# A change to a kernel

A Trainium2 kernel in raw Bass. Each change is traced through the code before it is run; then its result is given, and at the end why.

## The inputs

The reference program's inputs, by name, type and shape:

~~~text
x: float32 [4, 1024, 256]
ctx_768: float32 [4, 64, 192]
L0_xattn_Wq1: float32 [256, 1024]
L0_xattn_Wk1: float32 [256, 1024]
L0_xattn_Wv1: float32 [256, 1024]
L0_xattn_Wo1: float32 [1024, 256]
L0_xattn_bo1: float32 [256]
L0_xattn_Wq2: float32 [256, 1024]
L0_xattn_Wk2: float32 [192, 1024]
L0_xattn_Wv2: float32 [192, 1024]
L0_xattn_Wo2: float32 [1024, 256]
L0_xattn_bo2: float32 [256]
L0_xattn_Wp: float32 [256, 2048]
L0_xattn_bp: float32 [2048]
L0_xattn_W2: float32 [1024, 256]
L0_xattn_b2: float32 [256]
L0_xattn_g1: float32 [256]
L0_xattn_be1: float32 [256]
L0_xattn_g2: float32 [256]
L0_xattn_be2: float32 [256]
L0_xattn_g3: float32 [256]
L0_xattn_be3: float32 [256]
~~~

## The kernel

This version passes the check below. Parts that the changes do not touch are left out, as marked.

~~~python
from collections import namedtuple
from contextlib import ExitStack
import concourse.bass as bass
from concourse import mybir
from concourse.alu_op_type import AluOpType as ALU
F32 = mybir.dt.float32
F32R = mybir.dt.float32r
ACT = mybir.ActivationFunctionType
AX = mybir.AxisListType
PART = 128
# ... lines 11 to 25 stand in the diff
class Waits:
    def __init__(self, engine):
        self.engine, self.seen = engine, {}
    def wait_ge(self, semaphore, value):
        if self.seen.get(semaphore.name, 0) < value:
            self.engine.wait_ge(semaphore, value)
            self.seen[semaphore.name] = value
def numbered(keys):
    return {key: i + 1 for i, key in enumerate(keys)}
def block_kernel(nc, x, ctx, Wq1, Wk1, Wv1, Wo1, bo1, Wq2, Wk2, Wv2, Wo2, bo2, Wp, bp, W2, b2,
                 g1, be1, g2, be2, g3, be3, out):
    B, N, DIM = x.shape
    M, CD = ctx.shape[1:]
    INNER = Wq1.shape[1]
# ... lines 40 to 45 left out
    KT = DIM // PART
    PAIRS = HEADS // 2
    TILES = N // PART
    CHUNKS = N // BANK
    TPC = BANK // PART
    FT = FF // PART
    CREST = CD - PART
# ... lines 53 to 57 left out
    PRING = PAIRS + 1
# ... lines 59 to 64 left out
    with stack:
# ... lines 66 to 69 left out
        def overlay(*specs):
            with ExitStack() as scope:
                return [scope.enter_context(nc.sbuf_tensor(n, [PART, *shape], dt)) for n, shape, dt in specs]
# ... lines 73 to 75 left out
        cols = sb("cols", [PART, 6, KT])
        bp_col = sb("bp_col", [PART, 2 * FT])
        rows = sb("rows", [PART, 3, DIM])
        xres = sb("xres", [PART, 2, TILES, DIM])
# ... lines 80 to 82 left out
        mv1 = sb("mv1", [PART, TILES, 2])
# ... lines 84 to 86 left out
        rs1 = sb("rs1", [PART, TILES])
# ... lines 88 to 94 left out
        (oT, pT, vT, acc, qk1, sums, qk0, shift, maxima, raw_qk, wqk, raw_v, wv, wo1) = overlay(
# ... lines 96 to 102 left out
            ("shift", [BANK], F32R),
# ... lines 104 to 106 left out
            ("raw_v", [KT, BANK], F32),
            ("wv", [2, KT, BANK], F32R),
            ("wo1", [PAIRS, DIM], F32R))
        qk = (qk0, qk1)
        _, *places = overlay(("oT_kept", [PRING, N], F32),
                             *((f"oT_part{n}", [PAIRS, PART], F32R) for n in range(4)))
        oT_parts = (places[0:2], places[2:4])
        wo1_hi = wv[:, :, :, :].rearrange("p w k n -> p (w k n)")
        _, wo1_in = overlay(
# ... lines 116 to 123 stand in the diff
            ("keys2", [B, KT, INNER], F32),
            ("kv2", [2, PAIRS, B * M], F32),
            ("wo2", [PAIRS, DIM], F32),
            ("ctx_sb", [2, CD], F32),
            ("ctxT", [2, B, M], F32))
        (values2,) = overlay(("values2", [B // 2, PAIRS, 2, DIM], F32))
        QF = 2 * FF // 4
        (wp0, wp1, wp2, wp3, _, crossB, valuesB_lo, turned_lo0, turned_lo1, w2, _, turned_lo2, _, valuesA, valuesA_lo, _,
         crossA, probs0, probs1, probs2, nmax2, lsum2, rsum2, _, turned0, turned1, turned2, valuesB) = overlay(
            *((f"wp{q}", [2, KT, 2, QF // 2], F32R) for q in range(4)),
            ("oT_rest", [N], F32),
            ("crossB", [2, KT, INNER], F32R),
# ... lines 136 to 151 left out
        (wp0_in, wp1_in, wp2_in, wp3_in, _, w2_in) = overlay(
            *((f"wp{q}_in", [2, KT, 2, QF // 2], F32) for q in range(4)), ("before_w2", [9 * N], F32),
            ("w2_in", [2, FT, DIM], F32))
# ... lines 155 to 158 left out
        (_, uT0, _, uT1, _, gate, _, u_full) = overlay(
            ("wp_kept", [9 * N], F32),
            ("uT0", [2, FT, BANK], F32R),
            ("w2_kept", [7 * N], F32),
            ("uT1", [2, FT, BANK], F32R),
            ("crossA_kept", [N], F32),
# ... lines 165 to 172 left out
        banks = {"S0a": SC[0][:, 0:BANK], "S0b": SC[0][:, BANK:], "S1a": SC[1][:, 0:BANK],
                 "S1b": SC[1][:, BANK:], "T0": FS[:, 0:BANK], "T1": FS[:, BANK:], "PV": PX[:, 0:BANK], "PJ": PX[:, BANK:]}
# ... lines 175 to 180 left out
        x_loaded = (s.x_loaded0, s.x_loaded1)
        wkv2_loaded = (s.wkv2_loaded0, s.wkv2_loaded1, s.wkv2_loaded2, s.wkv2_loaded3)
# ... lines 183 to 185 left out
        ORDER = [0, B - 1, *range(1, B - 1)]
        FORDER = [(i + NCH // 2) % NCH for i in range(NCH)]
        TURNS = [(norm, i) for norm in (1, 2, 3) for i in range(NCH)]
        turn_of = {key: i for i, key in enumerate(TURNS)}
        ROWS_A = [(norm, i) for norm, i in TURNS if norm == 1 and i >= CHUNKS or norm == 2 and i < CHUNKS]
        rows_of_a, rows_of_v = numbered(ROWS_A), numbered(key for key in TURNS if key not in ROWS_A)
        def full_by_a(key, k):
            return key[0] == 1 and key[1] < CHUNKS or k == 0 and (key not in ROWS_A or key[1] % 2)
        full_a = numbered((key, k) for key in TURNS for k in range(KT) if full_by_a(key, k))
        full_v = numbered((key, k) for key in TURNS for k in range(KT) if not full_by_a(key, k))
        stat_of = numbered(
            [(1, t) for t in range(TILES)]
            + [key for b in range(B - 1) for key in
               [(2, TILES * (b - 1) + t) for t in range(TILES) if b] + [(1, TILES * (b + 1) + t) for t in range(TILES)]]
# ... lines 200 to 208 stand in the diff
                    else (s.ln_rows, TPC * rows_of_v[key]))
        def turned_by(key, k=KT - 1):
            return KT * turn_of[key] + k + 1
# ... lines 212 to 215 left out
        def weights_of(P):
            c = (P % PAIRS) * PART
            return slice(c, c + PART)
        CTX_BANKS = ("S0a", "S0b", "S1a", "S1b", "PV", "PJ")
        TURN_BANKS = ("T0", "T1", "PV", "PJ")
        WQ2_BANKS = ("PV", "PJ", "S0a", "S0b")
# ... lines 222 to 257 left out
        def _(e):
            need = Waits(e)
            free = dict.fromkeys(banks, ((s.const, 0),))
            def bank_free(*names):
                for name in names:
                    for semaphore, value in free[name]:
                        need.wait_ge(semaphore, value)
            def turn_half(key, k, bank):
                need.wait_ge(*rows_there(key))
                need.wait_ge(s.const, 3)
                bank_free(bank)
                for j in range(TPC):
                    last = e.transpose(banks[bank][:, j * PART:(j + 1) * PART],
                                       xn[:, j, k * PART:(k + 1) * PART], ident[:, :])
                last.then_inc(s.ln_turned, 1)
                free[bank] = ((s.hT_lo, turned_by(key, k)),)
            def turn_norm(key, through=("T0", "T1")):
                for k, bank in enumerate(through):
                    turn_half(key, k, bank)
            def normed(key):
                need.wait_ge(s.hT_hi, turned_by(key))
                need.wait_ge(s.hT_lo, turned_by(key))
            def rouse(n):
                need.wait_ge(s.const, 1)
                for _ in range(n):
                    e.matmul(banks["S1b"][0:DH, 0:DH], ones[:, :], ones[:, :], start=True, stop=True)
            def context_turn():
                for a in range(2):
                    for k, rows_k in ((0, PART), (1, CREST)):
                        bank = TURN_BANKS[2 * a + k]
                        need.wait_ge(s.ctx_loaded, 16)
                        need.wait_ge(s.const, 3)
# ... lines 290 to 308 stand in the diff
                        bank = WQ2_BANKS[2 * k + h]
                        need.wait_ge(s.wq2_loaded, 16)
                        bank_free(bank)
                        for j in range(4):
                            p = 4 * h + j
                            last = e.transpose(banks[bank][:, j * PART:(j + 1) * PART],
                                               wq2[:, k, p * PART:(p + 1) * PART], ident[:, :])
                        last.then_inc(s.wq2_turned, 1)
                        free[bank] = ((s.wq2T_in_v if h else s.wq2T_in, k + 1),)
# ... lines 318 to 324 stand in the diff
                        r = slice(head * DH, (head + 1) * DH)
                        last = e.matmul(banks[bank][:, k * B * M:(k + 1) * B * M], wq2T[r, p, k * PART:(k + 1) * PART],
                                        kv2[r, 0, p, :], start=True, stop=True)
                last.then_inc(s.keys2_product, 1)
                for semaphore, bank in zip((s.keys2_v, s.keys2_a), fold_banks(p)):
                    free[bank] = ((semaphore, p + 1),)
            def fold_values(n):
                half, b2 = divmod(n, B // 2)
                need.wait_ge(s.wo2_loaded, 16)
# ... lines 334 to 340 stand in the diff
                                        wo2[r, p, :], start=True, stop=True)
                last.then_inc(s.values2_product, 1)
                for head, bank in enumerate(fold_banks(n % 2)):
                    free[bank] = ((s.values2_a, 2 * n + head + 1),)
            def project_qk(P, u, bank="PJ"):
                kind, c = (1 if u < 2 else 0), u % 2
                need.wait_ge(s.wqk_split, 2 * (P + 1))
                normed((1, P // PAIRS * CHUNKS + c))
                bank_free(bank)
                for i, (w, h) in enumerate(TERMS):
                    for k in range(KT):
                        last = e.matmul(banks[bank], wqk[:, P % 2, w, kind, k, :],
                                        hT[:, h, k, c * BANK:(c + 1) * BANK],
                                        start=(i == k == 0), stop=(i == 2 and k == KT - 1))
                last.then_inc(s.qk_projected, 1)
                free[bank] = ((s.split_lo, qk_of[P, u]),)
            def project_v(D, jt, bank="PJ"):
                need.wait_ge(s.wv_split, 2 * (D + 1))
# ... lines 359 to 366 left out
            def first_score(C, t, half, head):
                P, c = C // CHUNKS, C % CHUNKS
                bank = PASS_BANKS[head][half]
                need.wait_ge(s.split_hi, qk_of[P, 2 + c])
                need.wait_ge(s.split_hi, qk_of[P, half])
# ... lines 372 to 379 left out
            def turn_max(C, bank):
                need.wait_ge(s.max_in, C + 1)
                need.wait_ge(s.const, 3)
# ... lines 383 to 385 left out
            def score(R, part, head):
# ... lines 387 to 389 left out
                if part < len(TERMS):
                    for u in (2 + c, jt // TPC):
                        need.wait_ge(s.split_hi, qk_of[P, u])
# ... lines 393 to 398 left out
                else:
                    need.wait_ge(s.shift_in, C + 1)
                    need.wait_ge(s.const, 8)
                    e.matmul(bank, pick[r, :], shift[r, :], start=False, stop=True).then_inc(s.scored, 1)
                    free[f"S{R % 2}" + "ab"[head]] = ((s.exponential, R + 1),)
            def attend(R):
                C, jt = R // TILES, R % TILES
                D, p = C // (4 * CHUNKS), C // CHUNKS % 4
                need.wait_ge(s.v_copied, TILES * D + jt + 1)
                need.wait_ge(s.exponential, R + 1)
# ... lines 409 to 418 left out
            def sum_keys(C, bank="PJ"):
                need.wait_ge(s.probs_added, (TILES - 1) * (C + 1))
                need.wait_ge(s.const, 5)
# ... lines 422 to 427 left out
            def sum_two(C, bank):
                need.wait_ge(s.probs_added, (TILES - 1) * (C + 2))
                need.wait_ge(s.const, 5)
# ... lines 431 to 473 left out
            def score2(i):
                j, half_n = i // TILES, i // TPC % 2
                for half in range(2):
# ... lines 477 to 479 left out
                    if j:
                        need.wait_ge(s.keys2_lo, KT * j)
# ... lines 482 to 492 left out
            def turn2(i):
                for half in range(2):
                    bank = f"T{half}"
                    need.wait_ge(s.scaled2, i + 1)
# ... lines 497 to 518 left out
            def ffn_up(c, f, halves=(1, 0)):
                i = c * FT + f
                q, o = f * 4 // FT, f % (FT // 4) * PART
                for which in halves:
                    bank = ("S0", "S1")[f % 2] + "ba"[which]
                    normed((3, c))
                    need.wait_ge(s.ffn_split, 4 * (q + 1))
# ... lines 526 to 532 left out
                    free[bank] = ((s.gelu if which else s.gated, i + 1),)
            def ffn_down(c, j):
                bank = ("PV", "PJ")[j % 2]
                need.wait_ge(s.u_hi, FT * (c + 1))
                need.wait_ge(s.u_lo, FT * (c + 1))
                need.wait_ge(s.ffn_split, 16)
                bank_free(bank)
                for i, (o, h) in enumerate(TERMS):
                    for f in range(FT):
                        last = e.matmul(banks[bank][:, 0:DIM], uT[c % 2][:, o, f, j * PART:(j + 1) * PART],
                                        w2[:, h, f, :], start=(i == f == 0), stop=(i == 2 and f == FT - 1))
                last.then_inc(s.down_product, 1)
                free[bank] = ((s.y_added, TPC * c + j + 1),)
# ... lines 546 to 559 stand in the diff
                for head in range(2):
                    first_score(*next_part(0, n), head)
# ... lines 562 to 567 stand in the diff
                for jt in range(TILES):
                    for part in range(len(TERMS) + 1):
                        for head in range(2):
                            score(TILES * C + jt, part, head)
# ... lines 572 to 574 left out
                if C == NC - 1:
                    sum_keys(C - 1, "T0")
                elif C and C % 2 == 0:
                    sum_two(C - 2, "T0")
# ... lines 579 to 600 left out
            for c in range(NCH + 1):
                for f in range(FT):
                    if c < NCH:
                        ffn_up(c, f, (1, 0) if c or f else (0,))
                    if f == 5 and c + 1 < NCH:
                        turn_norm((3, c + 1))
# ... lines 607 to 609 left out
        def _(e):
            need = Waits(e)
            def ln_stats(src, mv_of, key):
                n, slot = stat_of[key], key[1] % TILES
                need.wait_ge(s.ln_agg, n - TILES if n > TILES else 0)
                e.bn_stats(stats[:, slot, :], src).then_inc(s.ln_stats, 1)
# ... lines 616 to 622 stand in the diff
                e.reciprocal(rs, sd[:, 0:rs.shape[-1]]).then_inc(s.ln_rstd, 1)
            def negate_means(mv, b):
                need.wait_ge(s.ln_turned, KT * CHUNKS * b)
                e.tensor_scalar(negmean[:, :], mv, -1.0, None, ALU.mult).then_inc(s.ln_negated, 1)
            def ln_rows(key, root, src, mv, rs, slots=range(TPC)):
                need.wait_ge(s.ln_rstd, root)
                need.wait_ge(s.ln_turned, KT * turn_of[key])
                for j in slots:
                    e.tensor_scalar(xn[:, j, :], src(j), mv[:, j, 0:1], rs[:, j:j + 1],
# ... lines 632 to 638 stand in the diff
                ln_rows((2, i), root2[i], lambda j: xf[:, i % 4, j, :], mv2[:, t0:t0 + TPC], rs2[:, t0:t0 + TPC], slots)
            def norm3(i, slots=range(TPC)):
                t0 = TPC * FORDER[i]
                need.wait_ge(xf_loaded[i % 4], 16 * xf_loads(NCH + i))
                ln_rows((3, i), root_of[3, int(t0 >= NT - TILES)], lambda j: xf[:, i % 4, j, :], mv3[:, t0:t0 + TPC],
                        rs3[:, t0:t0 + TPC], slots)
            def turn_half(key, k, bank):
# ... lines 646 to 652 stand in the diff
                    need.wait_ge(s.hT_full_v, full_v[key, k])
                else:
                    need.wait_ge(s.hT_full, full_a[key, k])
                e.tensor_tensor(lo, banks[bank], hi.bitcast(F32), ALU.subtract).then_inc(s.hT_lo, 1)
            def turn_norm(key, through=("T0", "T1")):
                for k, bank in enumerate(through):
                    turn_half(key, k, bank)
            def context_turn():
                bpt = PART // M
                for a in range(2):
                    for k, rows_k in ((0, PART), (1, CREST)):
                        need.wait_ge(s.ctx_turned, 2 * a + k + 1)
                        e.tensor_copy(ctxT[0:rows_k, k, a * bpt:(a + 1) * bpt, :],
                                      banks[TURN_BANKS[2 * a + k]][0:rows_k, 0:PART].rearrange("p (b m) -> p b m", b=bpt)
                                      ).then_inc(s.ctx_copied, 1)
            def fold_keys(p):
                need.wait_ge(s.keys2_product, p + 1)
                need.wait_ge(s.ctx_product, 2 * PAIRS)
# ... lines 671 to 678 left out
            def split_qk(P, u, bank="PJ"):
                kind, c = (1 if u < 2 else 0), u % 2
                span = slice(c * BANK, (c + 1) * BANK)
                need.wait_ge(s.split_hi, qk_of[P, u])
                hi, lo = (qk[P % 2][:, 2 * kind + w, span] for w in range(2))
                e.scalar_tensor_tensor(lo, banks[bank], SCALE if kind == 0 else 1.0, hi.bitcast(F32),
                                       ALU.mult, ALU.subtract).then_inc(s.split_lo, 1)
# ... lines 686 to 690 left out
            def gather_max(C):
                need.wait_ge(s.row_max, passed(C, TPC - 1, CHUNKS - 1, 1))
                need.wait_ge(s.max_turned, C)
                need.wait_ge(s.const, 8)
                e.tensor_reduce(maxima[:, :].rearrange("p (h n) -> p h n", h=2)[:, :, 0:TPC], nmax[:, :, :, :], AX.X,
                                ALU.min).then_inc(s.max_in, 1)
            def make_shift(C, bank):
                need.wait_ge(s.max_turned, C + 1)
                need.wait_ge(s.mask_made, 1)
                need.wait_ge(s.scored, 2 * TILES * C)
                e.tensor_tensor(shift[:, :].rearrange("p (t n) -> p t n", t=TPC),
                                banks[bank][:, 0:PART].unsqueeze(1).to_broadcast([PART, TPC, PART]),
                                mask[:, :].unsqueeze(2).to_broadcast([PART, TPC, PART]), ALU.mult).then_inc(s.shift_in, 1)
            def invert_sums(C, halves=(0, 1)):
                part = slice(halves[0] * BANK // 2, (halves[-1] + 1) * BANK // 2)
                need.wait_ge(s.sum_copied, C + 1)
                e.reciprocal(sums[:, C % 2, part], sums[:, C % 2, part]).then_inc(s.sum_inverse, len(halves))
# ... lines 708 to 711 left out
            def out1(b, t, bank="PJ"):
                need.wait_ge(s.out1_product, TILES * b + t + 1)
                need.wait_ge(s.bias_added, bias_of[1, TILES * b + t])
# ... lines 715 to 734 left out
            def soften2(i):
# ... lines 736 to 739 left out
                need.wait_ge(s.scaled2, max(i - 1, 0))
# ... lines 741 to 765 left out
            def out2(i):
                need.wait_ge(s.out2_product, i + 1)
                need.wait_ge(s.bias_added, bias_of[2, i])
                rows_of = xf[:, i // TPC % 4, i % TPC, :]
                e.tensor_tensor(rows_of, banks[("PJ", "PV")[i % 2]][:, 0:DIM], rows_of, ALU.add
                                ).then_inc(s.x2_added, 1)
# ... lines 772 to 785 left out
                                ALU.subtract).then_inc(s.u_lo, 1)
            def ffn_down(c, j):
                need.wait_ge(s.down_product, TPC * c + j + 1)
# ... lines 789 to 815 stand in the diff
                b, n = divmod(C, BC)
                if C + 1 < NC:
                    for i in range(TILES):
# ... lines 819 to 871 left out
            for c in range(NCH + 1):
                for f in range(FT):
# ... lines 874 to 877 left out
                    if f == 5 and c + 1 < NCH:
                        turn_norm((3, c + 1))
# ... lines 880 to 882 left out
        def _(e):
            need = Waits(e)
            def ln_root(var, root, stat):
                need.wait_ge(s.ln_agg, stat_of[stat])
                need.wait_ge(s.const, 4)
# ... lines 888 to 894 stand in the diff
                for j in range(TPC):
                    e.activation(xn[:, j, :], src(j), ACT.Identity, bias=negmean[:, t0 + j:t0 + j + 1]
                                 ).then_inc(s.ln_centred, 1)
                for j in range(TPC):
                    need.wait_ge(s.ln_centred, n + j + 1)
                    e.activation(xn[:, j, :], xn[:, j, :], ACT.Copy, scale=rs[:, t0 + j:t0 + j + 1]
                                 ).then_inc(s.ln_rows_a, 1)
            def norm1(i):
                b, t0 = i // CHUNKS, i % CHUNKS * TPC
                norm_rows((1, i), lambda j: xres[:, b % 2, t0 + j, :], rs1, t0)
            def norm2(i):
                t0 = TPC * i
# ... lines 907 to 921 left out
                elif norm == 3:
                    need.wait_ge(s.up_product, 2 * FT * (i - 1))
            def turn_half(key, k, bank):
# ... lines 925 to 931 stand in the diff
                if (key, k) in full_a:
                    need.wait_ge(s.hT_hi, turned_by(key, k))
                    e.activation(banks[bank], banks[bank], ACT.Identity, bias=b, scale=g).then_inc(s.hT_full, 1)
# ... lines 935 to 943 stand in the diff
                    e.copy(wq2T[:, 0:4, k * PART:(k + 1) * PART],
                           banks[WQ2_BANKS[2 * k]].rearrange("p (j n) -> p j n", j=4)).then_inc(s.wq2T_in, 1)
            def fold_keys(p):
                need.wait_ge(s.keys2_product, p + 1)
                need.wait_ge(s.ctx_product, 2 * PAIRS)
                e.activation(keys2[:, :, :, p * PART + DH:(p + 1) * PART],
                             banks[fold_banks(p)[1]].rearrange("p (k b m) -> p b k m", k=KT, b=B), ACT.Copy, scale=SCALE
                             ).then_inc(s.keys2_a, 1)
            def fold_values(n):
                half, b2 = divmod(n, B // 2)
                need.wait_ge(s.values2_product, n + 1)
                need.wait_ge(s.keys2_product, PAIRS)
                for head, bank in enumerate(fold_banks(n % 2)):
                    e.copy(values2[:, b2, 2 * half:2 * half + 2, head, :],
                           banks[bank].rearrange("p (o n) -> p o n", o=2)).then_inc(s.values2_a, 1)
            def split_qk(P, u, bank="PJ"):
                kind, c = (1 if u < 2 else 0), u % 2
                need.wait_ge(s.qk_projected, qk_of[P, u])
                if P >= 2:
                    need.wait_ge(s.scored, 4 * TILES * (P - 1))
                e.activation(qk[P % 2][:, 2 * kind, c * BANK:(c + 1) * BANK], banks[bank], ACT.Copy,
                             scale=SCALE if kind == 0 else 1.0).then_inc(s.split_hi, 1)
            def copy_v(D, jt, bank="PJ"):
# ... lines 967 to 971 left out
                e.copy(vT[:, v_slot(D, jt), :], banks[bank]).then_inc(s.v_copied, 1)
            def exponential(R):
# ... lines 974 to 976 left out
                if R >= TILES:
                    need.wait_ge(s.attended, R - TILES + 1)
                    need.wait_ge(s.probs_added, (TILES - 1) * (R // TILES - 1) + max(jt, 1))
                e.activation(pT[:, jt].rearrange("p h n -> p (h n)"), SC[R % 2][:, :], ACT.Exp
                             ).then_inc(s.exponential, 1)
            def write_oT(C):
# ... lines 983 to 990 left out
                e.copy(oT[:, P % PRING, c * BANK:(c + 1) * BANK], banks["S0a" if C + 1 < NC else "PV"]).then_inc(s.oT_written, 1)
            def split_wo1(q):
                need.wait_ge(s.wo1_loaded, 16)
                need.wait_ge(s.values2_stored, 16)
                e.copy(wo1_made[:, 2 * q:2 * q + 2, :], wo1_in[:, 2 * q:2 * q + 2, :]).then_inc(s.wo1_made_a, 1)
            def split_oT(C, b, t):
                j = t % TPC
                need.wait_ge(s.oT_scaled, BC * (b + 1) - (1 if t < TPC else 0))
                if j < 2:
                    need.wait_ge(s.attended, TILES * C + 2 * j + 1)
                    need.wait_ge(s.probs_added, (TILES - 1) * C + max(2 * j, 1))
# ... lines 1002 to 1006 left out
            def copy_sums(C, bank="PJ"):
                need.wait_ge(s.summed, summed_by(C))
                need.wait_ge(s.oT_scaled, C - 1)
                e.copy(sums[:, C % 2, :], banks[bank]).then_inc(s.sum_copied, 1)
            def copy_two(C, bank):
                need.wait_ge(s.summed, summed_by(C))
                for o in range(2):
# ... lines 1014 to 1018 left out
                    last.then_inc(s.sum_copied, 1)
# ... lines 1020 to 1027 left out
            def split_keys(j, k):
                hi, lo = (keys_hl[j % 2][:, w, k, :] for w in range(2))
                need.wait_ge(s.keys2_loaded, 16 * (j + 1))
                e.copy(hi, lo.bitcast(F32)).then_inc(s.keys2_hi, 1)
            def split_values(j, half):
# ... lines 1033 to 1036 left out
                e.copy(hi, lo.bitcast(F32)).then_inc(s.values2_hi, 1)
            def exponential2(i):
# ... lines 1039 to 1051 left out
                e.activation(probs[i % 3][:, BANK:], probs[i % 3][:, BANK:], ACT.Exp).then_inc(s.exp2, 1)
# ... lines 1053 to 1058 left out
            def ffn_up(c, f):
# ... lines 1060 to 1066 left out
                need.wait_ge(s.gated, i + 1)
                need.wait_ge(s.down_product, TPC * (c - 1) if c >= 2 else 0)
                e.copy(uT[c % 2][:, 0, f, :], u_full[:, i % 3, :]).then_inc(s.u_hi, 1)
            def fetch_table(function, n):
# ... lines 1071 to 1087 stand in the diff
            for i in range(TILES):
# ... lines 1089 to 1094 stand in the diff
                b, n = divmod(C, BC)
                norm_chunk = norm1 if b + 1 < B else norm2
                for jt in range(TILES):
                    exponential(TILES * C + jt)
                if n == BC - 7 and b + 1 < B:
                    ln_root(mv1[:, :, 1], (1, b + 1), (1, TILES * (b + 2) - 1))
                if n == BC - 7 and b + 1 == B:
                    ln_root(mv2[:, 0:NT - TILES, 1], (2, 0), (2, NT - TILES - 1))
# ... lines 1103 to 1149 left out
        def _(e):
# ... lines 1151 to 1155 left out
            def split_wqk(P):
                flat = "p i k n -> p (i k n)"
                need.wait_ge(s.wqk_loaded, 32 * (P + 1))
# ... lines 1159 to 1161 left out
            def split_wv(D):
                flat = "p k n -> p (k n)"
                need.wait_ge(s.wv_loaded, 16 * (D + 1))
# ... lines 1165 to 1168 left out
            def add_bias1(i):
                b, t0 = i // CHUNKS, i % CHUNKS * TPC
                for t in range(t0, t0 + TPC):
                    need.wait_ge(*rows_there((1, i)))
                    need.wait_ge(s.rows_loaded, 48)
                    e.tensor_tensor(xres[:, b % 2, t, :], xres[:, b % 2, t, :], rows[:, 0, :], ALU.add
                                    ).then_inc(s.bias_added, 1)
            def add_bias2(i, slots):
                for j in slots:
                    need.wait_ge(*rows_there((2, i)))
                    e.tensor_tensor(xf[:, i % 4, j, :], xf[:, i % 4, j, :], rows[:, 1, :], ALU.add
                                    ).then_inc(s.bias_added, 1)
            def add_bias3(i):
                need.wait_ge(*rows_there((3, i)))
                need.wait_ge(s.rows_loaded, 48)
                e.tensor_tensor(xf[:, i % 4], xf[:, i % 4], rows[:, 2:3, :].to_broadcast([PART, TPC, DIM]), ALU.add
                                ).then_inc(s.bias3_added, 1)
            def add_probs(R):
                C, jt = R // TILES, R % TILES
                total = acc[:, C % ARING]
                need.wait_ge(s.exponential, R + 1)
                if jt == 1:
                    need.wait_ge(s.summed, summed_by(C - ARING) if C >= ARING else 0)
                    e.tensor_tensor(total, pT[:, jt - 1], pT[:, jt], ALU.add).then_inc(s.probs_added, 1)
                else:
                    need.wait_ge(s.probs_added, (TILES - 1) * C + jt - 1)
                    e.tensor_tensor(total, total, pT[:, jt], ALU.add).then_inc(s.probs_added, 1)
            def scale_oT(C):
                there = oT[:, C // CHUNKS % PRING, C % CHUNKS * BANK:(C % CHUNKS + 1) * BANK]
                need.wait_ge(s.sum_inverse, 2 * (C + 1))
                need.wait_ge(s.oT_written, C + 1)
                e.tensor_tensor(there, there, sums[:, C % 2, :], ALU.mult).then_inc(s.oT_scaled, 1)
            def split_oT(C, b, t):
# ... lines 1202 to 1204 left out
                if j < 2:
                    need.wait_ge(s.attended, TILES * C + 2 * j + 2)
                    need.wait_ge(s.probs_added, (TILES - 1) * C + 2 * j + 1)
# ... lines 1208 to 1213 left out
            def scale2(i):
                P3 = probs[i % 3][:, :].rearrange("p (h m) -> p h m", h=HEADS)
                need.wait_ge(s.soft_inverse, i + 1)
                e.tensor_tensor(P3, P3, rsum2[:, i % 2, :].unsqueeze(2).to_broadcast([PART, HEADS, M]), ALU.mult
                                ).then_inc(s.scaled2, 1)
            def split_keys(j, k, half):
# ... lines 1220 to 1222 left out
                if half:
                    last.then_inc(s.keys2_lo, 1)
# ... lines 1225 to 1228 left out
            def split_ffn(n):
# ... lines 1230 to 1232 left out
                if n % 2:
                    part = slice(q * f4, (q + 1) * f4)
                    split_weights(w2_in[:, 1, part], w2[:, 0, part], w2[:, 1, part], s.ffn_split, n)
                else:
                    split_weights(wp_in[q][:, 1], wp[q][:, 0], wp[q][:, 1], s.ffn_split, n)
            FFN_SPLITS = [i for i in range(TILES + 6, NT) if i % TILES in (6, 7, 0)]
            e.memset(ones[:, :], 1.0).then_inc(s.const, 1)
            e.memset(ident[:, :], 0.0).then_inc(s.const, 1)
            need.wait_ge(s.const, 2)
            e.affine_select(out=ident[:, :], in_=ident[:, :], compare_op=ALU.not_equal, fill=1.0, base=0,
                            pattern=[[-1, PART]], channel_multiplier=1).then_inc(s.const, 1)
            e.memset(eps[:, :], EPS).then_inc(s.const, 1)
            e.memset(maxima[:, :], 0.0).then_inc(s.const, 1)
            e.memset(pick[:, :].bitcast(F32), 0.0).then_inc(s.const, 1)
            need.wait_ge(s.const, 6)
            for r in (0, DH):
                e.memset(pick[r:r + TPC, :].bitcast(F32), 1.0).then_inc(s.const, 1)
# ... lines 1250 to 1258 stand in the diff
                add_bias1(c)
            for C in range(NC):
                (P, c), (b, n) = divmod(C, CHUNKS), divmod(C, BC)
# ... lines 1262 to 1293 left out
                add_bias3(c)
        @block.sync
        def _(e):
# ... lines 1297 to 1302 stand in the diff
                    e.dma_start(raw_qk[:, i], w.rearrange("(k p) n -> p k n", p=PART)[:, :, weights_of(P)]
                                ).then_inc(s.wqk_loaded, 16)
            def load_wv(D):
                c = D % GROUPS_B * BANK
                need.wait_ge(s.wv_split, 2 * D)
                e.dma_start(raw_v[:, :, :], Wv1.rearrange("(k p) n -> p k n", p=PART)[:, :, c:c + BANK]
                            ).then_inc(s.wv_loaded, 16)
# ... lines 1310 to 1313 left out
            def load_values2(j):
# ... lines 1315 to 1317 left out
                for head in range(2):
                    e.dma_start(values[j % 2][1][head * DH:(head + 1) * DH, :, :].bitcast(F32),
                                values2_dram[half * M:(half + 1) * M, b2, :, head, :]).then_inc(s.values2_loaded, 16)
# ... lines 1321 to 1325 left out
            e.dma_start(ctx_sb[:, :, :], ctx.rearrange("b m c -> (b m) c").rearrange("(a p) c -> p a c", p=PART)
                        ).then_inc(s.ctx_loaded, 16)
            for i, w in enumerate((Wk2, Wv2)):
# ... lines 1329 to 1342 stand in the diff
                e.dma_start(rows[:, i, :], v.rearrange("(a n) -> a n", a=1).to_broadcast([PART, DIM])
                            ).then_inc(s.rows_loaded, 16)
            load_wqk(1)
            e.dma_start(wo1_in[:, :, :], Wo1.rearrange("(q p) n -> p q n", p=PART)).then_inc(s.wo1_loaded, 16)
            e.dma_start(bp_col[:, :], bp.rearrange("(f p) -> p f", p=PART),
                        allow_slow_non_contiguous=True).then_inc(s.bp_loaded, 16)
            need.wait_ge(s.keys2_a, PAIRS)
            need.wait_ge(s.keys2_v, PAIRS)
            e.dma_start(keys2_dram, keys2[:, :, :, :].rearrange("p b k n -> p b (k n)")).then_inc(s.keys2_stored, 16)
            need.wait_ge(s.values2_a, PAIRS * (B // 2))
            e.dma_start(values2_dram, values2[:, :, :, :, :]).then_inc(s.values2_stored, 16)
            load_x(1)
            for P in range(B * PAIRS):
# ... lines 1356 to 1368 left out
                if P % PAIRS == 1 and b:
                    need.wait_ge(s.x1_added, TILES * b)
                    e.dma_start(x1_dram[b - 1], xres[:, (b - 1) % 2]).then_inc(s.x1_stored, 16)
# ... lines 1372 to 1386 left out
            need.wait_ge(s.probs_added, (TILES - 1) * NC)
# ... lines 1388 to 1408 left out
            for i in range(NCH):
                b, t0 = ORDER[FORDER[i] // CHUNKS], FORDER[i] % CHUNKS * TPC
                pieces = [slice(0, TPC)] if i + 1 < NCH else [slice(j, j + 1) for j in range(TPC)]
                for part in pieces:
                    need.wait_ge(s.y_added, TPC * i + part.stop)
                    e.dma_start(out[b, (t0 + part.start) * PART:(t0 + part.stop) * PART, :].rearrange(
                        "(t p) d -> p t d", p=PART), xf[:, i % 4, part]).then_inc(s.y_stored, 16)
# ... lines 1416 to 1441 left out
~~~

## The check

Each version is built for the chip and then run in the instruction-level simulator with its race detector on. The run must end, and the outputs must be finite and agree with the reference within bounds. A version can fail by a data race, a semaphore race, a deadlock, NaN or inf, wrong values, a read of memory that it has not written, or a refusal by the build. The simulator fills memory that was never written with NaN and refuses most reads of bytes that still belong to an earlier tile. The race detector takes semaphore waits and drains, with what follows from them, as order. Queue order serves between TensorE's matmuls and transposes, except in the row-tile case below; on another engine it does not order a compute instruction's write after an earlier compute instruction's read, whatever the distance. It also counts as data races, when nothing orders them, two engines on one PSUM bank and 32-partition quadrant, reads included; two matmuls from different row tiles of one tiling mode into one bank and quadrant; and two Pool instructions in which different Q7 cores both read or both write the same 16 partitions, the cores being counted from each operand's start partition. A wait on an engine's compute instruction covers its earlier compute instructions. Most reads of SBUF or PSUM bytes last written under another tensor's name are refused, padding included.

## Change 1, to the kernel above

~~~diff
--- before.py
+++ after.py
@@ -11,15 +11,15 @@
 BANK = 512
 EPS = 1e-5
 SEMAPHORES = """
-    x_loaded0 x_loaded1 cols_loaded ctx_loaded wkv2_loaded0 wkv2_loaded1 wkv2_loaded2 wkv2_loaded3 wqk_loaded wv_loaded wq2_loaded wo2_loaded
+    x_loaded0 x_loaded1 cols1_loaded cols_loaded ctx_loaded wkv2_loaded0 wkv2_loaded1 wkv2_loaded2 wkv2_loaded3 wqk_loaded wv_loaded wq2_loaded wo2_loaded
     wo1_loaded rows_loaded bp_loaded keys2_stored values2_stored keys2_loaded values2_loaded wp_loaded w2_loaded
     xf_loaded0 xf_loaded1 xf_loaded2 xf_loaded3 x1_stored x2_stored y_stored
-    const mask_made padded wqk_split wv_split ffn_split probs_added bias_added bias3_added scaled2 keys2_lo
+    const mask_made wqk_split wv_split ffn_split probs_added bias_added bias3_added scaled2 keys2_lo
     ctx_turned ctx_product wq2_turned keys2_product values2_product ln_turned qk_projected v_projected first_scored0 first_scored1
     max_turned scored attended summed out1_product scored2 turned2 out2_product up_product down_product
     ctx_copied wq2T_in_v keys2_v ln_stats ln_agg ln_rstd ln_rows ln_negated hT_full_v hT_lo split_lo row_max max_in
     sum_inverse oT_scaled oT_hi oT_lo wo1_made_a wo1_lo wo1_stored wo1_hi wo1_again x1_added x2_added soft_max soft_sub soft_sum soft_inverse p2T_v gated u_lo y_added
-    ln_root ln_centred ln_rows_a hT_hi hT_full kv2_a wq2T_in keys2_a values2_a split_hi v_copied shift_in exponential oT_written sum_copied
+    ln_root ln_centred ln_rows_a hT_hi hT_full ctx_copied_a kv2_a wq2T_in keys2_a values2_a split_hi v_copied shift_in exponential oT_written sum_copied
     keys2_hi keys2_lo_v exp2_first exp2 p2T_a gelu u_hi values2_hi values2_lo
 """
 Semaphores = namedtuple("Semaphores", SEMAPHORES.split())
@@ -116,8 +116,10 @@
             ("kept_all", [(PRING + TILES) * N + TILES * BANK + (2 * ARING + 3) * BANK + 8 * N + PART
                           + 10 * KT * PART + 3 * KT * BANK], F32), ("wo1_in", [PAIRS, DIM], F32))
         _, wo1_made = overlay(("oT_first", [PRING - 2, N], F32), ("wo1_made", [PAIRS, DIM], F32R))
-        (wkv2, wq2, wq2T, _, keys2, kv2, wo2, ctx_sb, ctxT) = overlay(
-            ("wkv2", [2, 2, INNER], F32),
+        (wkv2, wkv2_rest, _, wq2, wq2T, _, keys2, kv2, wo2, ctx_sb, ctxT) = overlay(
+            ("wkv2", [2, INNER], F32),
+            ("wkv2_rest", [2, INNER // 2], F32),
+            ("wkv2_left", [INNER], F32),
             ("wq2", [KT, INNER], F32),
             ("wq2T", [PAIRS, DIM], F32),
             ("oT_last", [N], F32),
@@ -200,9 +202,11 @@
             + [(2, TILES * (B - 2) + t) for t in range(TILES)]
             + [key for i in range(NT + 3) for key in
                [(3, i - 3)] * (i >= 3) + [(2, TILES * (B - 1) + i)] * (i < TILES)])
-        root_of = numbered([(1, b) for b in range(B)] + [(2, 0), (2, B - 1), (2, B), (3, 0), (3, 1)])
+        root_of = numbered([(1, 0), (1, B)] + [(1, b) for b in range(1, B)] + [(2, 0), (2, B - 1), (2, B), (3, 0), (3, 1)])
         root2 = {cc: root_of[(2, 0) if ORDER[cc // CHUNKS] < B - 1 else (2, B - 1 + cc % CHUNKS)] for cc in range(NCH)}
         bias_of = numbered([(1, t) for t in range(NT)] + [(2, i) for i in range(NT)])
+        CTX_ORDER = [(i, TPC * half + p) for i in range(2) for half in range(PAIRS // TPC) for p in (0, 2, 1, 3)]
+        ctx_of = numbered(CTX_ORDER)
         qk_of = numbered((P, u) for P in range(B * PAIRS) for u in (0, 2, 1, 3))
         def rows_there(key):
             return ((s.ln_rows_a, TPC * rows_of_a[key]) if key in rows_of_a
@@ -290,19 +294,25 @@
                         bank_free(bank)
                         e.transpose(banks[bank][0:rows_k, 0:PART], ctx_sb[:, a, k * PART:k * PART + rows_k],
                                     ident[:, :]).then_inc(s.ctx_turned, 1)
-                        free[bank] = ((s.ctx_copied, 2 * a + k + 1),)
-            def context_product(n):
-                i, p = divmod(n, PAIRS)
-                bank = CTX_BANKS[n % 6]
+                        free[bank] = ((s.ctx_copied, 2 * a + k + 1),) + (((s.ctx_copied_a, a + 1),) if k else ())
+            def context_products(g):
                 need.wait_ge(s.ctx_copied, 4)
-                need.wait_ge(s.padded, 2)
-                need.wait_ge(wkv2_loaded[2 * i + 2 * p // PAIRS], 32)
-                bank_free(bank)
-                for k in range(2):
-                    last = e.matmul(banks[bank][:, 0:B * M], wkv2[:, i, k, p * PART:(p + 1) * PART], ctxT[:, k, :, :],
-                                    start=(k == 0), stop=(k == 1))
-                last.then_inc(s.ctx_product, 1)
-                free[bank] = ((s.kv2_a, n + 1),)
+                need.wait_ge(s.ctx_copied_a, 2)
+                need.wait_ge(wkv2_loaded[g], 32)
+                for n in range(4 * g, 4 * g + 4):
+                    i, p = CTX_ORDER[n]
+                    bank = CTX_BANKS[n % 6]
+                    bank_free(bank)
+                    e.matmul(banks[bank][:, 0:B * M], wkv2[:, i, p * PART:(p + 1) * PART], ctxT[:, 0, :, :],
+                             start=True, stop=False)
+                for n in range(4 * g, 4 * g + 4):
+                    i, p = CTX_ORDER[n]
+                    bank = CTX_BANKS[n % 6]
+                    r = slice(n % 2 * CREST, (n % 2 + 1) * CREST)
+                    c = p // TPC * BANK // 2 + p % 2 * PART
+                    e.matmul(banks[bank][:, 0:B * M], wkv2_rest[r, i, c:c + PART], ctxT[r, 1, :, :],
+                             start=False, stop=True).then_inc(s.ctx_product, 1)
+                    free[bank] = ((s.kv2_a, n + 1),)
             def turn_wq2():
                 for k in range(KT):
                     for h in range(PAIRS // 4):
@@ -318,7 +328,7 @@
             def fold_keys(p):
                 need.wait_ge(s.wq2T_in, KT)
                 need.wait_ge(s.wq2T_in_v, KT)
-                need.wait_ge(s.kv2_a, p + 1)
+                need.wait_ge(s.kv2_a, ctx_of[0, p])
                 bank_free(*fold_banks(p))
                 for k in range(KT):
                     for head, bank in enumerate(fold_banks(p)):
@@ -334,7 +344,7 @@
                 bank_free(*fold_banks(n % 2))
                 for o in range(2):
                     p = 2 * half + o
-                    need.wait_ge(s.kv2_a, PAIRS + p + 1)
+                    need.wait_ge(s.kv2_a, ctx_of[1, p])
                     for head, bank in enumerate(fold_banks(n % 2)):
                         r = slice(head * DH, (head + 1) * DH)
                         last = e.matmul(banks[bank][:, o * DIM:(o + 1) * DIM], kv2[r, 1, p, b2 * PART:(b2 + 1) * PART],
@@ -546,14 +556,16 @@
             rouse(10)
             context_turn()
             rouse(3)
-            for n in range(2 * PAIRS):
-                context_product(n)
+            for g in range(4):
+                context_products(g)
+                if g == 2:
+                    turn_norm((1, 0))
             turn_wq2()
-            turn_norm((1, 0))
             for p in range(PAIRS):
+                if p == 3:
+                    turn_norm((1, 1))
                 fold_keys(p)
-            turn_norm((1, 1))
-            for u, bank in zip((0, 2, 1, 3), CTX_BANKS):
+            for u, bank in zip((0, 2, 1), CTX_BANKS):
                 project_qk(0, u, bank)
             for n in range(PAIRS // 2 * (B // 2)):
                 fold_values(n)
@@ -562,6 +574,7 @@
             for i in range(TILES):
                 project_v(0, i, ("S0a", "S0b", "S1a", "S1b")[i % 4])
             turn_max(0, "T1")
+            project_qk(0, 3, "PJ")
             project_qk(1, 0, "S1a")
             project_qk(1, 2, "S1b")
             for C in range(NC):
@@ -616,7 +629,7 @@
                 need.wait_ge(s.ln_stats, n)
                 e.bn_aggr(mv_of, stats[:, slot, :]).then_inc(s.ln_agg, 1)
             def stats1(b, t):
-                need.wait_ge(x_loaded[b % 2], 16 * (b // 2 + 1))
+                need.wait_ge(x_loaded[b % 2], 16 * (b // 2 + 1 + (b % 2 == 0 and (b > 0 or t >= TPC))))
                 ln_stats(xres[:, b % 2, t, :], mv1[:, t, :], (1, TILES * b + t))
             def ln_inverse(rs, root):
                 need.wait_ge(s.ln_root, root_of[root])
@@ -632,7 +645,7 @@
                                     ALU.subtract, ALU.mult).then_inc(s.ln_rows, 1)
             def norm1(i):
                 t0 = i * TPC
-                ln_rows((1, i), root_of[1, 0], lambda j: xres[:, 0, t0 + j, :], mv1[:, t0:t0 + TPC], rs1[:, t0:t0 + TPC])
+                ln_rows((1, i), root_of[1, B * i], lambda j: xres[:, 0, t0 + j, :], mv1[:, t0:t0 + TPC], rs1[:, t0:t0 + TPC])
             def norm2(i, slots):
                 t0 = TILES * ORDER[i // CHUNKS] + TPC * (i % CHUNKS)
                 need.wait_ge(xf_loaded[i % 4], 16 * xf_loads(i))
@@ -646,7 +659,7 @@
                 hi, lo = (hT[:, w, k, key[1] % 2 * BANK:(key[1] % 2 + 1) * BANK] for w in range(2))
                 need.wait_ge(s.hT_hi, turned_by(key, k))
                 if (key, k) in full_v:
-                    need.wait_ge(s.cols_loaded, 96)
+                    need.wait_ge(s.cols_loaded, 64)
                     which = key[0] - 1
                     e.tensor_scalar(banks[bank], banks[bank], cols[:, 2 * which, k:k + 1],
                                     cols[:, 2 * which + 1, k:k + 1], ALU.mult, ALU.add).then_inc(s.hT_full_v, 1)
@@ -789,27 +802,30 @@
                 need.wait_ge(s.bias3_added, c + 1)
                 e.tensor_tensor(xf[:, c % 4, j, :], banks[("PV", "PJ")[j % 2]][:, 0:DIM], xf[:, c % 4, j, :],
                                 ALU.add).then_inc(s.y_added, 1)
-            e.memset(wkv2[CREST:PART, :, 1, :], 0.0).then_inc(s.padded, 1)
-            e.memset(ctxT[CREST:PART, 1, :, :], 0.0).then_inc(s.padded, 1)
             context_turn()
-            for t in range(TILES):
+            for t in range(TPC):
                 stats1(0, t)
-            ln_inverse(rs1[:, :], (1, 0))
+            ln_inverse(rs1[:, 0:TPC], (1, 0))
             norm1(0)
+            for t in range(TPC, TILES):
+                stats1(0, t)
+            turn_half((1, 0), 0, "T0")
+            ln_inverse(rs1[:, TPC:], (1, B))
+            norm1(1)
             turn_wq2()
-            norm1(1)
             for p in range(PAIRS):
                 fold_keys(p)
-                if p == 3:
-                    turn_norm((1, 0))
+                if p == 1:
+                    turn_half((1, 0), 1, "T1")
             turn_norm((1, 1))
-            for u, bank in zip((0, 2, 1, 3), CTX_BANKS):
+            for u, bank in zip((0, 2, 1), CTX_BANKS):
                 split_qk(0, u, bank)
             for i in range(TILES):
                 for head in range(2):
                     row_max(*next_part(0, i), head)
             gather_max(0)
             make_shift(0, "T1")
+            split_qk(0, 3, "PJ")
             split_qk(1, 0, "S1a")
             split_qk(1, 2, "S1b")
             for C in range(NC):
@@ -888,7 +904,7 @@
                 need.wait_ge(s.ln_rstd, root_of[root] - 1)
                 e.activation(sd[:, 0:var.shape[-1]], var, ACT.Sqrt, bias=eps[:, 0:1]).then_inc(s.ln_root, 1)
             def norm_rows(key, src, rs, t0):
-                need.wait_ge(s.ln_negated, root_of[key[0], key[1] // CHUNKS] - 1 if key[0] == 1 else B)
+                need.wait_ge(s.ln_negated, key[1] // CHUNKS if key[0] == 1 else B)
                 need.wait_ge(s.ln_rstd, root_of[key[0], key[1] // CHUNKS])
                 need.wait_ge(s.ln_turned, KT * turn_of[key])
                 n = TPC * (rows_of_a[key] - 1)
@@ -925,7 +941,8 @@
                 which, c = key[0] - 1, key[1] % 2
                 g, b = cols[:, 2 * which, k:k + 1], cols[:, 2 * which + 1, k:k + 1]
                 need.wait_ge(s.ln_turned, turned_by(key, k))
-                need.wait_ge(s.cols_loaded, 96)
+                need.wait_ge(s.cols1_loaded, 32)
+                need.wait_ge(s.cols_loaded, 64 if which else 0)
                 hT_free(key)
                 e.activation(hT[:, 0, k, c * BANK:(c + 1) * BANK], banks[bank], ACT.Identity, bias=b, scale=g
                              ).then_inc(s.hT_hi, 1)
@@ -935,9 +952,17 @@
             def turn_norm(key, through=("T0", "T1")):
                 for k, bank in enumerate(through):
                     turn_half(key, k, bank)
+            def context_turn():
+                bpt = PART // M
+                for a in range(2):
+                    need.wait_ge(s.ctx_copied, 2 * a + 2)
+                    e.copy(ctxT[CREST:PART, 1, a * bpt:(a + 1) * bpt, :],
+                           banks[TURN_BANKS[2 * a + 1]][0:CREST, 0:PART].rearrange("p (b m) -> p b m", b=bpt)
+                           ).then_inc(s.ctx_copied_a, 1)
             def context_product(n):
+                i, p = CTX_ORDER[n]
                 need.wait_ge(s.ctx_product, n + 1)
-                e.copy(kv2[:, n // PAIRS, n % PAIRS, :], banks[CTX_BANKS[n % 6]][:, 0:B * M]).then_inc(s.kv2_a, 1)
+                e.copy(kv2[:, i, p, :], banks[CTX_BANKS[n % 6]][:, 0:B * M]).then_inc(s.kv2_a, 1)
             def turn_wq2():
                 for k in range(KT):
                     need.wait_ge(s.wq2_turned, 2 * k + 1)
@@ -1071,17 +1096,22 @@
                 need.wait_ge(s.const, 4)
                 e.activation(fetched[:, n:n + 1], eps[:, 0:1], function)
             fetch_table(ACT.Sqrt, 0)
+            context_turn()
             for n in range(2 * PAIRS):
                 context_product(n)
-                if n == TILES + 3:
-                    ln_root(mv1[:, :, 1], (1, 0), (1, TILES - 1))
+                if n == 5:
+                    ln_root(mv1[:, 0:TPC, 1], (1, 0), (1, TPC - 1))
+                if n == 11:
+                    turn_half((1, 0), 0, "T0")
+                if n == 13:
+                    ln_root(mv1[:, TPC:, 1], (1, B), (1, TILES - 1))
             turn_wq2()
+            turn_half((1, 0), 1, "T1")
             for p in range(PAIRS):
-                if p < KT:
-                    turn_half((1, 0), p, ("T0", "T1")[p])
+                if 4 <= p < 4 + KT:
+                    turn_half((1, 1), p - 4, ("T0", "T1")[p - 4])
                 fold_keys(p)
-            turn_norm((1, 1))
-            for u, bank in zip((0, 2, 1, 3), CTX_BANKS):
+            for u, bank in zip((0, 2, 1), CTX_BANKS):
                 split_qk(0, u, bank)
             for n in range(PAIRS // 2 * (B // 2)):
                 fold_values(n)
@@ -1089,6 +1119,7 @@
                 copy_v(0, i, ("S0a", "S0b", "S1a", "S1b")[i % 4])
                 if i == 1:
                     fetch_table(ACT.Exp, 1)
+            split_qk(0, 3, "PJ")
             split_qk(1, 0, "S1a")
             split_qk(1, 2, "S1b")
             for C in range(NC):
@@ -1250,9 +1281,8 @@
             need.wait_ge(s.const, 8)
             e.tensor_tensor(mask[:, :], ident[:, 0:TPC], ident[:, DH:DH + TPC], ALU.add).then_inc(s.mask_made, 1)
             need.wait_ge(s.const, 8)
-            need.wait_ge(*rows_there((1, 0)))
+            need.wait_ge(*rows_there((1, 1)))
             split_wqk(0)
-            need.wait_ge(*rows_there((1, 1)))
             split_wv(0)
             split_wqk(1)
             for c in range(CHUNKS):
@@ -1297,6 +1327,12 @@
             need = Waits(e)
             def load_x(b):
                 e.dma_start(xres[:, b % 2], x[b].rearrange("(t p) d -> p t d", p=PART)).then_inc(x_loaded[b % 2], 16)
+            def load_x_first(c):
+                t = slice(c * TPC, (c + 1) * TPC)
+                e.dma_start(xres[:, 0, t], x[0].rearrange("(t p) d -> p t d", p=PART)[:, t]).then_inc(x_loaded[0], 16)
+            def load_cols(i, v, there):
+                e.dma_start(cols[:, i, :], v.rearrange("(k p) -> p k", p=PART),
+                            allow_slow_non_contiguous=True).then_inc(there, 16)
             def load_wqk(P):
                 need.wait_ge(s.wqk_split, 2 * P)
                 for i, w in enumerate((Wq1, Wk1)):
@@ -1329,14 +1365,19 @@
                 for half in range(2):
                     part = slice(half * INNER // 2, (half + 1) * INNER // 2)
                     there = wkv2_loaded[2 * i + half]
-                    e.dma_start(wkv2[:, i, 0, part], w[0:PART, part]).then_inc(there, 16)
-                    e.dma_start(wkv2[0:CREST, i, 1, part], w[PART:CD, part]).then_inc(there, 16)
-            load_x(0)
+                    rest = slice(half * INNER // 4, (half + 1) * INNER // 4)
+                    e.dma_start(wkv2[:, i, part], w[0:PART, part]).then_inc(there, 16)
+                    e.dma_start(wkv2_rest[:, i, rest], w[PART:CD, part].rearrange("r (g n) -> g r n", g=2)
+                                ).then_inc(there, 16)
+                if i == 0:
+                    load_x_first(0)
+            for c, v in enumerate((g1, be1)):
+                load_cols(c, v, s.cols1_loaded)
+            load_x_first(1)
             e.dma_start(wq2[:, :, :], Wq2.rearrange("(k p) n -> p k n", p=PART)).then_inc(s.wq2_loaded, 16)
             load_wqk(0)
-            for i, v in enumerate((g1, be1, g2, be2, g3, be3)):
-                e.dma_start(cols[:, i, :], v.rearrange("(k p) -> p k", p=PART),
-                            allow_slow_non_contiguous=True).then_inc(s.cols_loaded, 16)
+            for i, v in enumerate((g2, be2, g3, be3)):
+                load_cols(2 + i, v, s.cols_loaded)
             e.dma_start(wo2[:, :, :], Wo2.rearrange("(q p) n -> p q n", p=PART)).then_inc(s.wo2_loaded, 16)
             load_wv(0)
             for i, v in enumerate((bo1, bo2, b2)):
~~~

### Trace

**Step 1, the hunks in order.**
- Semaphores: `cols1_loaded` and `ctx_copied_a` added, `padded` removed.
- Overlay: `wkv2` becomes `wkv2` [2, INNER], `wkv2_rest` [2, INNER/2] and an unused `wkv2_left` [INNER].
- `root_of` gains (1, B) as root 2. `CTX_ORDER` and `ctx_of` are new.
- TensorE: `context_products(g)` runs four full-K matmuls, then four CREST-row ones. The `kv2_a` waits use `ctx_of`. `turn_norm` moves to g == 2 and p == 3. `project_qk(0, 3)` moves after `turn_max`, into PJ.
- VectorE: `stats1` threshold, split LN for block 0, memsets removed, turn halves moved.
- `norm_rows` and the `cols` waits change.
- ScalarE: a second copy of the context rest into `ctxT[CREST:PART, 1]`, and a new interleaving.
- Pool: waits for rows (1, 1) before `split_wqk(0)`.
- Sync: `load_x_first(0)` and `(1)`, `load_cols`, and repacked weight loads.

**Step 2, overlay sizes.** `B * M` is 256 (two 128-row groups). The shapes are consistent with CREST 64, PAIRS 8, TPC 4, KT 2 and INNER 1024. Old `wkv2`: 2·2·1024 = 4096 floats. New: 2048 + 1024 + 1024 = 4096. Later offsets are unchanged. `values2` overlays this area; its writer waits `s.values2_product` and `need.wait_ge(s.keys2_product, PAIRS)`, both after the TensorE context reads.

**Step 3, do the packed rows match?** `CTX_ORDER` gives n = 0,1,2,3 → p = 0,2,1,3. The load `"r (g n) -> g r n"` cuts 512 columns into g = 0 (p 0,1) on partitions 0–63 and g = 1 (p 2,3) on 64–127. The read uses `r = slice(n % 2 * CREST, ...)`: n = 0 and 2 read rows 0–63, n = 1 and 3 rows 64–127. Column `c` is 0 for p 0 and 2, 128 for p 1 and 3. For n = 15: i = 1, p = 7, rows 64–127, c = 256 + 128, within 512. The values agree. The load pairs a [128, 256] destination with a [2, 64, 256] source of equal element count; no printed line shows the builder refusing that.

**Step 4, who writes `ctxT[64:128, 1]`?** VectorE writes rows 0–63. ScalarE writes the upper rows after `need.wait_ge(s.ctx_copied, 2 * a + 2)`, so both engines never read T1 or PJ together. TensorE waits `ctx_copied` 4 and `ctx_copied_a` 2. Thus the removed zero padding has no reader left: `wkv2_rest` is full on 128 partitions and the contraction is 64 rows. A ScalarE read of PSUM and a 4-byte SBUF write are legal.

**Step 5, row tiles in one bank.** Bank n % 6 gets a K = 128 matmul, then a K = 64 one. These are different tiling modes, not two row tiles of one mode. Matmul n + 6 has the same parity and waits `kv2_a` n + 1 first. Each group opens four different banks, so no `start` clears another sum. This closes on the bank list.

**Step 6, can the new interleaving deadlock?** ScalarE after n = 5 needs `ln_agg` 4; VectorE gives it before waiting root 1. TensorE after n = 11 needs `ln_rows` 4, which VectorE's `norm1(0)` gives. ScalarE's half 0 needs `ln_turned` 1, already behind that. VectorE's half 0 needs the ScalarE work at n = 11, earlier than the root at n = 13. `norm1(1)` needs `ln_turned` 2 and root 2, both reachable. TensorE at p = 3 needs `hT_lo` 2; VectorE supplies it after `fold_keys(1)`, whose products precede p = 3. ScalarE needs `ln_turned` 3 only before its fold 4. No cycle among the printed waits.

**Step 7, moved `project_qk(0, 3)`.** `qk_of` order 0, 2, 1, 3 is kept on TensorE, ScalarE and VectorE. `first_score` for C = 0 reads u = 2 and u = 0, 1, so u = 3 is not needed early. `bank_free("PJ")` covers the bank. `make_shift(0)` waits on nothing from u = 3.

**Step 8, roots and columns.** (1, 0) = 1, (1, B) = 2, (1, 1) = 3. `norm_rows` formerly waited root − 1 = b and now waits `key[1] // CHUNKS` = b. `cols1_loaded` 32 and `cols_loaded` 64 are both full totals. VectorE's read of the norm 1 columns is covered through `hT_hi`, whose ScalarE producer waited `cols1_loaded`.

**Step 9, Pool.** Rows (1, 1) no longer imply that wq2 is turned. Could `wqk` or `wv` cover live bytes? By `kept_all`, `wqk` and `wv` lie beyond 17N + 8N plus rings, over 25600 floats. The context overlay ends near 24448. Disjoint.

**Step 10, the x loads.** `load_x_first(0)` and `load_x_first(1)` both end in `.then_inc(x_loaded[0], 16)`. Between them the sync engine issues the Wv2 loads, two column loads and no wait. VectorE's first `stats1(0, 0)` waits `16 * (0 + 1 + 0)` = 16; t = 4 waits 32. Can 16 be met by other increments than those of the first DMA? Each DMA adds 16 single increments from engines that finish independently. For example, 12 from the first and 4 from the second make 16, while tiles 0–3 have not all landed. The Trainium skill's "DMA: Bandwidth & Descriptors" says that one issuing engine's DMAs do not complete in FIFO order and that two in flight on one semaphore can meet such a wait early. Is there an ordering line? `Waits` adds none, and nothing in the printed sync stream between the two loads waits on `x_loaded0`. The suspicion stays open.

**Step 11, other partial waits.** Each `wkv2_loaded` is waited at its full 32, and `cols1_loaded` is separate from `cols_loaded`. `wqk_loaded` 32 is a total too, since `load_wqk(1)` waits `wqk_split` 2. The wait at b = 2 is 48; its load is past the full 32. Only the wait for 16 is partial while two DMAs are in flight.

**Step 12, weighing.** The values, overlay, banks and wait graph hold on the printed lines. The wait on `x_loaded0` for 16 can be met by increments of either first load, on the kernel's first statistics. The reads of `xres` behind it are therefore also loosely ordered, but the ambiguous wait is met first. The forecast is a semaphore race; the remaining doubt is whether the detector treats increments of one DMA queue as ordered.

Verdict before the run: it fails with a semaphore race (chance of passing: 17 in 100).

### Result

The version failed with a semaphore race.

~~~text
SemaphoreRace: DVE (I-14090) waits for semaphore $100 x_loaded0 >= 16, which can be met by SP (I-24490) (incremented it to 16) and also by SP (I-24497) (incremented it to 32): on hardware the wait may pass after either.
~~~

## Trying a fix

Step 10 found this. DVE (I-14090) is `stats1(0, 0)`, waiting for 16 on `x_loaded0`; SP (I-24490) and SP (I-24497) are `load_x_first(0)` and `load_x_first(1)`. The second load needs its own semaphore, which keeps both loads in flight.

~~~diff
--- before.py
+++ after.py
@@ -14,5 +14,5 @@
     x_loaded0 x_loaded1 cols1_loaded cols_loaded ctx_loaded wkv2_loaded0 wkv2_loaded1 wkv2_loaded2 wkv2_loaded3 wqk_loaded wv_loaded wq2_loaded wo2_loaded
     wo1_loaded rows_loaded bp_loaded keys2_stored values2_stored keys2_loaded values2_loaded wp_loaded w2_loaded
-    xf_loaded0 xf_loaded1 xf_loaded2 xf_loaded3 x1_stored x2_stored y_stored
+    xf_loaded0 xf_loaded1 xf_loaded2 xf_loaded3 x1_stored x2_stored y_stored x_rest_loaded
     const mask_made wqk_split wv_split ffn_split probs_added bias_added bias3_added scaled2 keys2_lo
     ctx_turned ctx_product wq2_turned keys2_product values2_product ln_turned qk_projected v_projected first_scored0 first_scored1
@@ -630,5 +630,8 @@
                 e.bn_aggr(mv_of, stats[:, slot, :]).then_inc(s.ln_agg, 1)
             def stats1(b, t):
-                need.wait_ge(x_loaded[b % 2], 16 * (b // 2 + 1 + (b % 2 == 0 and (b > 0 or t >= TPC))))
+                if b == 0 and t >= TPC:
+                    need.wait_ge(s.x_rest_loaded, 16)
+                else:
+                    need.wait_ge(x_loaded[b % 2], 16 * (b // 2 + 1))
                 ln_stats(xres[:, b % 2, t, :], mv1[:, t, :], (1, TILES * b + t))
             def ln_inverse(rs, root):
@@ -1330,5 +1333,6 @@
             def load_x_first(c):
                 t = slice(c * TPC, (c + 1) * TPC)
-                e.dma_start(xres[:, 0, t], x[0].rearrange("(t p) d -> p t d", p=PART)[:, t]).then_inc(x_loaded[0], 16)
+                e.dma_start(xres[:, 0, t], x[0].rearrange("(t p) d -> p t d", p=PART)[:, t]
+                            ).then_inc((x_loaded[0], s.x_rest_loaded)[c], 16)
             def load_cols(i, v, there):
                 e.dma_start(cols[:, i, :], v.rearrange("(k p) -> p k", p=PART),
~~~

`x_loaded0` gets 16 from the first half alone, and tiles 4 to 7 wait for the full 16 of `x_rest_loaded`. Later even blocks return to `16 * (b // 2 + 1)`, the count before the change, so any left-out waiter likely fits. One semaphore more stays below the 256 on the core, of which some are reserved, with about 115 names. The remaining risk is a fault in the new interleaving that this race hid. Chance of passing: 77 in 100.

The patched version passed the check.

The pass confirms that a semaphore of its own for the second half clears the race and that nothing behind it fails the check; the patched version was not run on a chip. The patch cures the fault: no order beyond the need is added, and the split load and its overlap stay. The price is one more semaphore. That left-out waiters fit the restored count rested on a guess at unprinted lines.

## Why change 1 failed

The rule stands in the Trainium skill's "DMA: Bandwidth & Descriptors": the engines of a DMA finish independently, so two DMAs in flight on one semaphore can fill a partial count together. Before the change a single `load_x(0)` supplied the whole 16, so the wait had one source. `bn_stats` could read stale `xres`, so a chip would be exposed too; the failing version was not run on one.

The trace in hindsight. Step 10 decided it, and step 11 rightly kept the suspicion to the one partial wait. Its reason for calling `wqk_loaded` 32 a total, that `load_wqk(1)` waits `wqk_split` 2, is borne out by the code. Step 8's 32 and 64 recount correctly as two and four loads.

Step 9's 24448 adds up from the context overlay, whose entries are all printed, with the shapes of step 2 and B = 4. The entries that place `wqk` and `wv` are partly left out, so their place was inferred from `kept_all`. Step 2's later offsets do hold: 2048 + 1024 + 1024 = 4096.

The closing doubt, whether the detector orders DMAs of one queue, is settled by the message: it does not take the second load's increments as ordered after the first's. The patched version's pass also closes, for the simulator, the deadlock, bank and packed-row questions.

To carry over. When one DMA is split into two that increment the same semaphore, check every wait for less than their sum: unless the second's increments are ordered after that wait, or after the increments that it counts, the partial wait needs such an order or its own semaphore.
